# Overlapping the z preparation (input transposes, projection, hi/lo split) with the first score tile, on new PSUM banks

A Trainium2 kernel in raw Bass, reviewed for correctness before it was run.

## The reference

~~~python
import numpy as np
import jax
import jax.numpy as jnp
def _softmax(x, axis=-1):
    return jax.nn.softmax(x, axis=axis)
def _gelu(x):
    return jax.nn.gelu(x, approximate=True)
def _silu(x):
    return jax.nn.silu(x)
def _sigmoid(x):
    return jax.nn.sigmoid(x)
def _layernorm(x, axis=-1, eps=1e-05):
    m = jnp.mean(x, axis=axis, keepdims=True)
    v = jnp.var(x, axis=axis, keepdims=True)
    return (x - m) / jnp.sqrt(v + eps)
def _scatter_add(tgt, idx, src, axis=0):
    return tgt.at[idx].add(src)
def _segment_sum(src, seg, n):
    return jax.ops.segment_sum(src, seg, n)
kernel_name = 'mk_adj_resnorm_d2_adj_r2_a4bab5'
def setup_inputs(seed: int=0):
    np.random.seed(seed)
    _w = jnp.asarray
    def _rec_inputs():
        import jax
        import jax.numpy as jnp
        _gk = jax.random.key(seed)
        x = -0.001003 + 1 * jax.random.normal(jax.random.fold_in(_gk, 1), (6144, 128), jnp.float32)
        _w = (1.0 + jnp.arange(6144, dtype=jnp.float32)) ** (-0.5)
        _w = _w / _w.mean()
        _pij = jnp.clip(0.000651042 * _w[:, None] * _w[None, :], 0.0, 1.0)
        _a = jax.random.uniform(jax.random.fold_in(_gk, 2), (6144, 6144)) < _pij
        adj = _a.astype(jnp.int32)
        return (x, adj)
    x, adj = _rec_inputs()
    def _L0_gnn_setup():
        import jax, jax.numpy as jnp
        import numpy as np
        M = 6144
        N = 6144
        D = 128
        TEMPERATURE = 0.07
        NEG_PAD = jnp.float32(-2 ** 32 + 1)
        key = jax.random.key(seed)
        k1, k2, k3, k4 = jax.random.split(key, 4)
        xx_anchor = jax.random.normal(k1, (M, D), dtype=jnp.float32)
        inp = jax.random.normal(k2, (N, D), dtype=jnp.float32)
        adj = (jax.random.uniform(k3, (M, N)) < 0.002).astype(jnp.int32)
        limit = jnp.sqrt(6.0 / (D + D)).astype(jnp.float32)
        weight = jax.random.uniform(k4, (D, D), minval=-limit, maxval=limit, dtype=jnp.float32)
        return {'xx_anchor': xx_anchor, 'input': inp, 'adj': adj, 'weight': weight}
    _L0_gnn_all = _L0_gnn_setup()
    _L0_gnn_in = {k: v for k, v in _L0_gnn_all.items() if k in ('input', 'weight')}
    del _L0_gnn_all
    def _L1_gnn_setup():
        import jax, jax.numpy as jnp
        import numpy as np
        N = 4096
        IN_F = 128
        OUT_F = 128
        ALPHA = 0.2
        NEG_INF = -9000000000000000.0
        key = jax.random.key(seed)
        k1, k2, k3, k4, k5 = jax.random.split(key, 5)
        mole_out = jax.random.normal(k1, (N, IN_F), dtype=jnp.float32)
        adj = jax.random.randint(k2, (N, N), 0, 2, dtype=jnp.int32)
        W = jax.random.normal(k3, (IN_F, OUT_F), dtype=jnp.float32) / np.sqrt(IN_F)
        a1 = jax.random.normal(k4, (OUT_F,), dtype=jnp.float32) / np.sqrt(2 * OUT_F)
        a2 = jax.random.normal(k5, (OUT_F,), dtype=jnp.float32) / np.sqrt(2 * OUT_F)
        return {'mole_out': mole_out, 'adj': adj, 'W': W, 'a1': a1, 'a2': a2}
    _L1_gnn_all = _L1_gnn_setup()
    _L1_gnn_in = {k: v for k, v in _L1_gnn_all.items() if k in ('W', 'a1', 'a2')}
    del _L1_gnn_all
    return {'x': x, 'adj': adj, 'L0_gnn_input': _L0_gnn_in['input'], 'L0_gnn_weight': _L0_gnn_in['weight'], 'L1_gnn_W': _L1_gnn_in['W'], 'L1_gnn_a1': _L1_gnn_in['a1'], 'L1_gnn_a2': _L1_gnn_in['a2']}
def reference(x, adj, L0_gnn_input, L0_gnn_weight, L1_gnn_W, L1_gnn_a1, L1_gnn_a2):
    import jax
    import jax.numpy as jnp
    def _L0_gnn_ref(xx_anchor, input, adj, weight):
        import jax, jax.numpy as jnp
        import numpy as np
        M = 6144
        N = 6144
        D = 128
        TEMPERATURE = 0.07
        NEG_PAD = jnp.float32(-2 ** 32 + 1)
        anchor_adj = jnp.einsum('md,de,ne->mn', xx_anchor, weight, input)
        scores = jnp.where(adj > 0, anchor_adj, NEG_PAD)
        atten = jax.nn.softmax(scores / TEMPERATURE, axis=1)
        return atten @ input
    def _L1_gnn_ref(mole_out, adj, W, a1, a2):
        import jax, jax.numpy as jnp
        import numpy as np
        N = 4096
        IN_F = 128
        OUT_F = 128
        ALPHA = 0.2
        NEG_INF = -9000000000000000.0
        Wh = mole_out @ W
        s1 = Wh @ a1
        s2 = Wh @ a2
        e = jax.nn.leaky_relu(s1[:, None] + s2[None, :], negative_slope=ALPHA)
        att = jnp.where(adj > 0, e, NEG_INF)
        att = jax.nn.softmax(att, axis=1)
        h_prime = att @ Wh
        return jax.nn.elu(h_prime)
    x = _layernorm(x + _L0_gnn_ref(x, L0_gnn_input, adj, L0_gnn_weight), axis=-1)
    x = _layernorm(x + _L1_gnn_ref(x, adj, L1_gnn_W, L1_gnn_a1, L1_gnn_a2), axis=-1)
    return x
_drawn_inputs = setup_inputs
def setup_inputs(seed=0):
    import zlib
    import numpy as np
    out = dict(_drawn_inputs(seed))
    spreads = {}
    factors = {}
    for name, (base, spread) in spreads.items():
        noise = np.random.default_rng([zlib.crc32(name.encode()), seed]).standard_normal(out[name].shape)
        drawn = base * np.exp(spread * noise) if base else spread * noise
        out[name] = jnp.asarray(drawn.astype(out[name].dtype))
    for name, factor in factors.items():
        out[name] = (out[name] * factor).astype(out[name].dtype)
    return out
~~~

## The kernel before

This version passed the check below.

Parts that the change does not touch are left out, as marked.

~~~python
import math
from contextlib import ExitStack
import concourse.bass as bass
from concourse import mybir
P = 128
CHUNK = 512
QUARTERS = 4
LAG = 3
PT_SLOTS = 4
PV_LAG = 2
PARTS = 8
PART_SLOTS = 4
TEMPERATURE = 0.07
SLOPE = 0.2
EPS = 1e-5
SPLIT_SCALE = 64.0
MASK_BIG = 2.0 ** 60
PROB_SHIFT = 14 * math.log(2.0)
ALU = mybir.AluOpType
ACT = mybir.ActivationFunctionType
AX_X = mybir.AxisListType.X
F32, F16, BF16 = mybir.dt.float32, mybir.dt.float16, mybir.dt.bfloat16
I32 = mybir.dt.int32
RMAX = bass.bass_isa.ReduceOp.max
def build(nc, x, adj, inp, w0, w1, a1, a2, edge_rows, out):
    N, D = x.shape
    NB = N // P
    C = N // CHUNK
    QW = N // QUARTERS
    QC = C // QUARTERS
    PB = NB // PARTS
    BPC = CHUNK // P
    NSB = 4
    P1_SLOTS = min(8, N // CHUNK)
    NG = N // CHUNK
    NPT = 2
    assert D == P and N % (QUARTERS * CHUNK) == 0
    EXP_SCALE = 1.0 / (TEMPERATURE * SPLIT_SCALE * SPLIT_SCALE)
    with ExitStack() as ctx:
        def sb(name, shape, dt):
            return ctx.enter_context(nc.sbuf_tensor(name, shape, dt))
        def sem(name):
            return ctx.enter_context(nc.semaphore(name))
        ident = sb("ident", [P, P], F32)
        late = sb("late", [P, 1024], F32)
        zT = sb("zT", [P, 2, N], F16)
        vals = sb("vals", [P, NB, 2 * P], F16)
        adj_sb = sb("adj_sb", [P, QUARTERS, QW], I32)
        edge_sb = sb("edge_sb", [P, 2, QUARTERS, QW], BF16)
        neg_mask = edge_sb[:, 0]
        edges = edge_sb[:, 1]
        rows = sb("rows", [P, 2 * N + 2 * NB], F32)
        pT_hi = sb("pT_hi", [P, PT_SLOTS, CHUNK], F16)
        pT_lo = sb("pT_lo", [P, PT_SLOTS, CHUNK], F16)
        x1T = sb("x1T", [P, N], F32)
        w0_sb, w0T, w1T = (x1T[:, i * P:(i + 1) * P] for i in range(3))
# ... lines 57 to 74 left out
        ps = ctx.enter_context(nc.psum_tensor("ps", [P, 8, CHUNK], F32))
        SCORE0, PT0, PV, MISC = 0, NSB, NSB + NPT, NSB + NPT + 1
        def scores_bank(c):
            return ps[:, SCORE0 + c % NSB, :]
        def row_chunk(par, c, w=CHUNK):
            return rows[:, par * N + c * w:par * N + (c + 1) * w]
        col_of = late[:, 0:5 * NB].rearrange("p (s b) -> p s b", s=5)
        E_OF, D_OF, R_OF = 1, 2, 4
# ... lines 83 to 121 left out
        z_lo = sem("z_lo")
        vals_hi = sem("vals_hi")
        vals_lo = sem("vals_lo")
        x_turned, xT_hi_set, xT_lo_set = sem("x_turned"), sem("xT_hi_set"), sem("xT_lo_set")
        att_out = sem("att_out")
        max_set, bias_set = sem("max_set"), sem("bias_set")
        sum_set, inv_set, scaled_set = sem("sum_set"), sem("inv_set"), sem("scaled_set")
        u1_set, u_set, stats_set, moments_set = sem("u1_set"), sem("u_set"), sem("stats_set"), sem("moments_set")
        ve_set, rstd_set, x1_set = sem("ve_set"), sem("rstd_set"), sem("x1_set")
        x1_turned, x1T_set = sem("x1_turned"), sem("x1T_set")
        mask_set = sem("mask_set")
        exp_set = sem("exp_set")
        scored, masked = sem("scored"), sem("masked")
        turned, pT_hi_set, pT_lo_set, pv_done = sem("turned"), sem("pT_hi_set"), sem("pT_lo_set"), sem("pv_done")
        edges_set, edges_out = sem("edges_set"), [sem(f"edges_out{q}") for q in range(QUARTERS)]
        edgesT_in = [sem(f"edgesT_in{i}") for i in range(PART_SLOTS)]
        s_part, s_all = sem("s_part"), sem("s_all")
# ... lines 139 to 150 left out
        elu_set, v_set, stats4_set, moments4_set = sem("elu_set"), sem("v_set"), sem("stats4_set"), sem("moments4_set")
        ve4_set, rstd4_set, y_set, y_out = sem("ve4_set"), sem("rstd4_set"), sem("y_set"), [sem(f"y_out{i}") for i in range(2)]
        def after(eng, s, count):
            if not isinstance(count, int) or count > 0:
                eng.wait_ge(s, count)
        def alone(eng, s, count):
            if not isinstance(count, int):
                eng.to_reg(count)
            eng.wait_ge(ident_set, 1)
            eng.wait_ge(s, count)
        def at(k):
            return min(k, C - 1)
        def turn_of(t, c):
            return (1, c - LAG) if c >= LAG else (2, C - LAG + c)
        def tiles(eng, body):
            for t in range(4):
                body(t, t % 2, t)
            with eng.Fori(0, (NB - 6) // 2) as pair:
                for par in range(2):
                    body(2 * pair + 4 + par, par, None)
            for t in (NB - 2, NB - 1, NB, NB + 1):
                body(t, t % 2, t)
        def scores_of(known):
            return known is None or known < NB
        def turn_at(known, c):
            if known is None:
                return True
            off, _ = turn_of(known, c)
            return 0 <= known - off < NB
        def ends_tile(known):
            return known is None or known >= 2
        def groups(eng, body):
            for g in range(4):
# ... lines 184 to 189 left out
        block = ctx.enter_context(nc.Block())
        @block.sync
        def _(sp):
            inp_rows = inp.rearrange("(b p) d -> p b d", p=P)
            sp.dma_start(w0_sb, w0).then_inc(weights_in, 16)
            sp.dma_start(w1_sb, w1).then_inc(weights_in, 16)
            sp.dma_start(a21[:, 1:2], a1.rearrange("(d a) -> d a", a=1)).then_inc(weights_in, 16)
            sp.dma_start(a21[:, 0:1], a2.rearrange("(d a) -> d a", a=1)).then_inc(weights_in, 16)
            for q in range(QUARTERS):
                b = NB // QUARTERS
                dst = rows[:, q * b * P:(q + 1) * b * P].rearrange("p (b d) -> p b d", d=P)
                sp.dma_start(dst, inp_rows[:, q * b:(q + 1) * b, :]).then_inc(inp_in[q], 16)
            def store_edges(t, q):
                alone(sp, edges_set, QUARTERS * t + q + 1)
                sp.dma_start(edge_rows[bass.ds(t * P, P), q * QW:(q + 1) * QW], edges[:, q, :]).then_inc(edges_out[q], 16)
            def load_tile(t, par, known):
                if scores_of(known):
                    after(sp, x_turned, t)
                    sp.dma_start(xq[:], x[bass.ds(t * P, P), :]).then_inc(xq_in, 16)
                    for q in range(QUARTERS):
                        after(sp, mask_set, QUARTERS * (t - 1) + q + 1 if known != 0 else 0)
                        sp.dma_start(adj_sb[:, q, :], adj[bass.ds(t * P, P), q * QW:(q + 1) * QW]).then_inc(adj_in[q], 16)
                        if known != 0:
                            store_edges(t - 1, q)
                if known == NB:
                    for q in range(QUARTERS):
                        store_edges(t - 1, q)
                if known is None or 1 <= known <= NB:
                    after(sp, x1_turned, t - 2)
                    sp.dma_start(xr[:, 1 - par, :], x[bass.ds((t - 1) * P, P), :]).then_inc(xr_in[1 - par], 16)
            tiles(sp, load_tile)
            for q in range(QUARTERS):
                sp.wait_ge(edges_out[q], 16 * NB)
            sp.wait_ge(masked, C * NB)
            def move_group(g, par, known):
                if known is None or known < NG:
                    for i in range(PARTS):
                        done = NB * g + (i - PART_SLOTS + 1) * PB
                        after(sp, p1_set, done)
                        sp.dma_start_transpose(edgesT[:, i % PART_SLOTS],
                                               edge_rows[bass.ds(g * CHUNK, CHUNK), i * PB * P:(i + 1) * PB * P]
                                               ).then_inc(edgesT_in[i % PART_SLOTS], 16)
                if known != 0:
                    after(sp, y_set, g)
                    sp.dma_start(out[bass.ds((g - 1) * CHUNK, CHUNK), :].rearrange("(k p) d -> p k d", p=P),
                                 y_w[:, 1 - par]).then_inc(y_out[1 - par], 16)
            groups(sp, move_group)
            for i in range(2):
                sp.wait_ge(y_out[i], 16 * NG // 2)
        @block.gpsimd
        def _(pool):
            nc.gpsimd.memset(ident[:], 0.0).then_inc(const_set, 1)
            nc.gpsimd.memset(consts[:], -0.5).then_inc(const_set, 1)
            pool.wait_ge(const_set, 2)
            nc.gpsimd.affine_select(out=ident[:], in_=ident[:], compare_op=ALU.not_equal, fill=1.0, base=0,
                                    pattern=[[-1, P]], channel_multiplier=1).then_inc(ident_set, 1)
            b = NB // QUARTERS
            for q in range(QUARTERS):
                pool.wait_ge(inp_in[q], 16)
                nc.gpsimd.tensor_scalar(vals[:, q * b:(q + 1) * b, 0:P],
                                        rows[:, q * b * P:(q + 1) * b * P].rearrange("p (b d) -> p b d", d=P),
                                        SPLIT_SCALE, None, ALU.mult).then_inc(vals_hi, 1)
            def make_edges(t, q):
                after(pool, edges_out[q], 16 * t)
                alone(pool, mask_set, QUARTERS * t + q + 1)
                nc.gpsimd.tensor_scalar(edges[:, q, :], neg_mask[:, q, :], 1.0 / MASK_BIG, 1.0, ALU.mult,
# ... lines 256 to 273 left out
            def group_side(g, par, known):
                if known is None or known < NG:
                    if known is None or known > 0:
                        pool.wait_ge(acc_done, g)
                    if known is None or known < NG - 2:
                        pool.wait_ge(r_set, 1)
                        nc.gpsimd.tensor_copy(r_stage[:], col_of[:, R_OF, bass.ds((g + 2) * BPC, BPC)])
                    pool.wait_ge(x1T_set, NB)
                    nc.gpsimd.tensor_copy(x1_stage, x1T[:, bass.ds(g * CHUNK, CHUNK)]).then_inc(x1_staged, 1)
                if known == NG:
                    pool.wait_ge(ve4_set, g)
                    nc.gpsimd.tensor_tensor(rstd4, ve4, consts[:], ALU.pow).then_inc(rstd4_set, 1)
                elif known != 0:
                    if known is None or known >= 2:
                        alone(pool, ex_set, g - 1)
                    alone(pool, h_set, g)
# ... lines 290 to 294 left out
                    pool.wait_ge(elu_set, g)
                    if known is None or known >= 2:
                        pool.wait_ge(y_set, g - 1)
                    nc.gpsimd.tensor_tensor(v_w, ex_w, x1r_w, ALU.add).then_inc(v_set, 1)
                    pool.wait_ge(ve4_set, g)
                    nc.gpsimd.tensor_tensor(rstd4, ve4, consts[:], ALU.pow).then_inc(rstd4_set, 1)
            groups(pool, group_side)
        @block.tensor
        def _(pe):
            pe.wait_ge(ident_set, 1)
            pe.wait_ge(weights_in, 64)
            nc.tensor.transpose(ps[:, MISC, 0:P], w0_sb, ident[:])
            nc.tensor.transpose(ps[:, MISC, P:2 * P], w1_sb, ident[:]).then_inc(wT_turned, 1)
            pe.wait_ge(wT_copied, 1)
            nc.tensor.matmul(ps[:, PV, 0:2], w1T, a21[:], start=True, stop=True).then_inc(wa_made, 1)
            def turn_inp(c):
                pe.wait_ge(inp_in[c // QC], 16)
                after(pe, inpT_copied, c - 1)
                for b in range(BPC):
                    mm = nc.tensor.transpose(ps[:, c % 2, b * P:(b + 1) * P],
                                             rows[:, (c * BPC + b) * P:(c * BPC + b + 1) * P], ident[:])
                mm.then_inc(inp_turned, 1)
            turn_inp(0)
            for c in range(C):
                if c + 1 < C:
                    turn_inp(c + 1)
                pe.wait_ge(inpT_copied, c + 1)
                after(pe, z_lo, c - 1)
                nc.tensor.matmul(ps[:, 2 + c % 2, :], w0T, row_chunk(1, c), start=True, stop=True).then_inc(z_made, 1)
            def turn_x(t, par):
                pe.wait_ge(xq_in, 16 * (t + 1))
                after(pe, x1T_set, t - 3)
                nc.tensor.transpose(ps[:, MISC, 0:P], xq[:], ident[:]).then_inc(x_turned, 1)
            turn_x(0, 0)
            pe.wait_ge(z_lo, C)
            pe.wait_ge(vals_lo, QUARTERS)
            pe.wait_ge(wa_copied, 1)
            def attend(t_of, bc):
                n = C * t_of + bc
                pe.wait_ge(pT_lo_set, n + 1)
                if bc == 0:
                    after(pe, att_out, t_of)
                acc = ps[:, PV, 0:2 * P]
                s = bc % PT_SLOTS
                for b in range(BPC):
                    jb = bc * BPC + b
                    cols = slice(b * P, (b + 1) * P)
                    nc.tensor.matmul(acc, pT_hi[:, s, cols], vals[:, jb, :], start=(jb == 0), stop=False,
                                     skip_group_check=True)
                    mm = nc.tensor.matmul(acc[:, P:2 * P], pT_lo[:, s, cols], vals[:, jb, 0:P], start=False,
                                          stop=(jb == NB - 1), skip_group_check=True)
                mm.then_inc(pv_done, 1)
            def tile_steps(t, par, known):
                for c in range(C):
                    if turn_at(known, c):
                        off, bc = turn_of(t, c)
                        pb = par if off == 2 else 1 - par
                        n = C * (t - off) + bc
                        pe.wait_ge(exp_set, C * (t - off) + bc + 1)
                        after(pe, pT_lo_set, n + 1 - NPT)
                        for b in range(BPC):
                            mm = nc.tensor.transpose(ps[:, PT0 + bc % NPT, b * P:(b + 1) * P],
                                                     rows[:, pb * N + bc * CHUNK + b * P:pb * N + bc * CHUNK + (b + 1) * P],
                                                     ident[:])
                        mm.then_inc(turned, 1)
                    if scores_of(known):
                        if c == 0:
                            pe.wait_ge(xT_lo_set, t + 1)
                        after(pe, masked, C * t + c + 1 - NSB)
                        cols = slice(c * CHUNK, (c + 1) * CHUNK)
                        nc.tensor.matmul(scores_bank(c), xT_hi[:, par, :], zT[:, 0, cols], start=True, stop=False)
                        nc.tensor.matmul(scores_bank(c), xT_hi[:, par, :], zT[:, 1, cols], start=False, stop=False)
                        nc.tensor.matmul(scores_bank(c), xT_lo[:, par, :], zT[:, 0, cols], start=False,
                                         stop=True).then_inc(scored, 1)
                    if c < PV_LAG:
                        if known is None or known >= 1 and turn_at(known - 1, C + c - PV_LAG):
                            off, bc = turn_of(t, C + c - PV_LAG)
                            attend(t - off - 1, bc)
                    elif turn_at(known, c - PV_LAG):
                        off, bc = turn_of(t, c - PV_LAG)
                        attend(t - off, bc)
                    if c == at(5) and (known is None or known < NB - 1):
                        turn_x(t + 1, 1 - par)
                    if c == at(11) and ends_tile(known):
                        pe.wait_ge(x1_set, t - 1)
                        pe.wait_ge(xT_lo_set, t + 2 if known is None else min(known + 2, NB))
                        nc.tensor.transpose(ps[:, MISC, P:2 * P], xr[:, par, :], ident[:]).then_inc(x1_turned, 1)
            tiles(pe, tile_steps)
            pe.wait_ge(x1T_set, NB)
            for jb in range(NB):
                after(pe, wh_copied[jb % 2], (jb - 4) // 2 + 1)
                nc.tensor.matmul(ps[:, 4 + jb % 4, 0:P + 2], x1T[:, jb * P:(jb + 1) * P], w1_wa,
                                 start=True, stop=True).then_inc(wh_made, 1)
            pe.wait_ge(mean_repd, 1)
            nc.tensor.matmul(ps[:, 3, 0:P], mean_rep, w1_sb, start=True, stop=True).then_inc(mean_made, 1)
            def spread_r(r_col, out_cols):
                return nc.tensor.transpose(out_cols, r_col.to_broadcast([P, P]), ident[:])
            pe.wait_ge(r_set, 1)
            for g in range(2):
                for k in range(BPC):
                    mm = spread_r(col_of[:, R_OF, g * BPC + k:g * BPC + k + 1], ps[:, 4 + g, k * P:(k + 1) * P])
                mm.then_inc(r_turned, 1)
            pe.wait_ge(mean_set, 1)
            pe.wait_ge(d_col, 1)
            def group_products(g, par, known):
                if known is not None and known >= NG:
                    return
                if known == 1:
                    pe.wait_ge(r0_spread, 1)
                    pe.wait_ge(r_spread, 1)
                after(pe, h1_set, g - 1)
                for n in range(NB):
                    if known == 0:
                        pe.wait_ge(vals1_set, n + 1)
                    pe.wait_ge(p1_set, NB * g + n + 1)
                    for k in range(BPC):
                        mm = nc.tensor.matmul(ps[:, 4 * par + k, 0:P + 1], p1_slot(n)[:, k * P:(k + 1) * P],
                                              vals1[:, n, 0:P + 1], start=(n == 0), stop=(n == NB - 1))
                    mm.then_inc(p1_used, 1)
                pe.wait_ge(x1_staged, g + 1)
                if known is None or known < NG - 2:
                    for k in range(BPC):
                        spread_r(r_stage[:, k:k + 1], ps[:, 4 * par + k, 3 * P:4 * P])
                for k in range(BPC):
                    mm = nc.tensor.transpose(ps[:, 4 * par + k, 2 * P:3 * P], x1_stage[:, k * P:(k + 1) * P], ident[:])
                mm.then_inc(acc_done, 1)
            groups(pe, group_products)
        @block.scalar
        def _(act):
            act.wait_ge(wT_turned, 1)
            nc.scalar.copy(w0T, ps[:, MISC, 0:P])
            nc.scalar.copy(w1T, ps[:, MISC, P:2 * P]).then_inc(wT_copied, 1)
            def inpT_out(c):
                act.wait_ge(inp_turned, c + 1)
                nc.scalar.copy(row_chunk(1, c), ps[:, c % 2, :]).then_inc(inpT_copied, 1)
            inpT_out(0)
            for c in range(C):
                if c + 1 < C:
                    inpT_out(c + 1)
                act.wait_ge(z_made, c + 1)
                nc.scalar.activation(zT[:, 0, c * CHUNK:(c + 1) * CHUNK], ps[:, 2 + c % 2, :], ACT.Copy,
                                     scale=SPLIT_SCALE).then_inc(z_hi, 1)
            def xT_high(t, par):
                act.wait_ge(x_turned, t + 1)
                nc.scalar.activation(xT_hi[:, par, :], ps[:, MISC, 0:P], ACT.Copy, scale=SPLIT_SCALE).then_inc(xT_hi_set, 1)
            xT_high(0, 0)
            def tile_steps(t, par, known):
                for c in range(C):
                    if c == LAG + PV_LAG and ends_tile(known):
                        act.wait_ge(pv_done, C * (t - 1))
                        after(act, u_set, t - 2)
                        nc.scalar.copy(att[:], ps[:, PV, 0:2 * P]).then_inc(att_out, 1)
                    if turn_at(known, c):
                        off, bc = turn_of(t, c)
                        n = C * (t - off) + bc
                        act.wait_ge(turned, n + 1)
                        after(act, pv_done, n + 1 - PT_SLOTS)
                        nc.scalar.copy(pT_hi[:, bc % PT_SLOTS, :], ps[:, PT0 + bc % NPT, :]).then_inc(pT_hi_set, 1)
                    if known is None or 1 <= known <= NB:
                        if c == 0:
                            act.wait_ge(bias_set, t)
                            after(act, sum_set, t - 2)
                        nc.scalar.activation(row_chunk(1 - par, c), row_chunk(1 - par, c), ACT.Exp,
                                             bias=exp_bias[:, 1 - par:2 - par], scale=EXP_SCALE,
                                             accum_out=part_sum[:, 1 - par, c:c + 1]).then_inc(exp_set, 1)
                    if c == at(5) and (known is None or known < NB - 1):
                        xT_high(t + 1, 1 - par)
                    if c == at(11) and ends_tile(known):
                        act.wait_ge(x1_turned, t - 1)
                        nc.scalar.activation(x1T[:, bass.ds((t - 2) * P, P)], ps[:, MISC, P:2 * P], ACT.Copy,
                                             accum_out=x1_sums[:, bass.ds(t - 2, 1)]).then_inc(x1T_set, 1)
            tiles(act, tile_steps)
            for jb in range(0, NB, 2):
                act.wait_ge(wh_made, jb + 1)
                nc.scalar.copy(vals1[:, jb, :], ps[:, 4 + jb % 4, 0:P + 2]).then_inc(wh_copied[0], 1)
            act.wait_ge(s1_clamped, 1)
            nc.scalar.activation(col_of[:, R_OF, :], col_of[:, 3, :], ACT.Exp, scale=-(1.0 - SLOPE)).then_inc(r_set, 1)
            act.wait_ge(s2_shifted, 1)
# ... lines 473 to 476 left out
            for jb in range(NB):
                nc.scalar.activation(vals1[:, jb, 0:P], vals1[:, jb, 0:P], ACT.Copy,
                                     scale=col_of[:, D_OF, jb:jb + 1]).then_inc(vals1_set, 1)
                if jb == NB // 2:
                    act.wait_ge(r_turned, 2)
                    nc.scalar.copy(r_all[:, CHUNK:2 * CHUNK], ps[:, 5, :]).then_inc(r_spread, 1)
            def group_end(g, par, known):
                if known == 0:
                    return
                act.wait_ge(acc_done, g)
                act.wait_ge(inv1_set, g)
                if known is None or known >= 2:
                    act.wait_ge(v_set, g - 1)
                for k in range(BPC):
                    nc.scalar.activation(h1_w[:, k, :], ps[:, 4 * (1 - par) + k, 0:P], ACT.Copy, scale=den[:, 2, k:k + 1])
                if known is None or known < NG - 1:
                    nc.scalar.copy(r_all[:, bass.ds((g + 1) * CHUNK, CHUNK)].rearrange("p (k d) -> p k d", d=P),
                                   ps[:, 4 * (1 - par):4 * (1 - par) + BPC, 3 * P:4 * P]).then_inc(r_spread, 1)
                nc.scalar.copy(x1r_w, ps[:, 4 * (1 - par):4 * (1 - par) + BPC, 2 * P:3 * P]).then_inc(h1_set, 1)
                act.wait_ge(hneg_set, g)
                nc.scalar.activation(ex_w, h1_w, ACT.Exp).then_inc(ex_set, 1)
            groups(act, group_end)
        @block.vector
        def _(dve):
            dve.wait_ge(ident_set, 1)
            dve.wait_ge(wa_made, 1)
            nc.vector.tensor_copy(w1_wa[:, P:P + 2], ps[:, PV, 0:2]).then_inc(wa_copied, 1)
            inp_v = rows[:, 0:N].rearrange("p (b d) -> p b d", d=P)
            for c in range(C):
                dve.wait_ge(z_hi, c + 1)
                cols = slice(c * CHUNK, (c + 1) * CHUNK)
                nc.vector.scalar_tensor_tensor(out=zT[:, 1, cols], in0=ps[:, 2 + c % 2, :], scalar=SPLIT_SCALE,
                                               in1=zT[:, 0, cols], op0=ALU.mult, op1=ALU.subtract).then_inc(z_lo, 1)
                if c % QC == 0:
                    b = slice(c // QC * (NB // QUARTERS), (c // QC + 1) * (NB // QUARTERS))
                    dve.wait_ge(vals_hi, c // QC + 1)
                    nc.vector.scalar_tensor_tensor(out=vals[:, b, P:2 * P], in0=inp_v[:, b, :], scalar=SPLIT_SCALE,
                                                   in1=vals[:, b, 0:P], op0=ALU.mult, op1=ALU.subtract).then_inc(vals_lo, 1)
            def xT_low(t, par):
                dve.wait_ge(xT_hi_set, t + 1)
                nc.vector.scalar_tensor_tensor(out=xT_lo[:, par, :], in0=ps[:, MISC, 0:P], scalar=SPLIT_SCALE,
                                               in1=xT_hi[:, par, :], op0=ALU.mult, op1=ALU.subtract).then_inc(xT_lo_set, 1)
            def make_mask(t, q, known):
                dve.wait_ge(adj_in[q], 16 * (t + 1))
                after(dve, masked, C * (t - 1) + (q + 1) * QC if known != 0 else 0)
                after(dve, edges_set, QUARTERS * (t - 1) + q + 1 if known != 0 else 0)
                nc.vector.tensor_scalar(neg_mask[:, q, :], adj_sb[:, q, :], 0.0, -MASK_BIG, ALU.is_le,
                                        ALU.mult).then_inc(mask_set, 1)
            xT_low(0, 0)
            dve.wait_ge(vals_lo, QUARTERS)
            for q in range(QUARTERS // 2):
                make_mask(0, q, 0)
            def tile_steps(t, par, known):
                for c in range(C):
                    if scores_of(known):
                        dve.wait_ge(mask_set, QUARTERS * t + c // QC + 1)
                        after(dve, turned, C * (t - 2) + c + 1 if known is None or known >= 2 else 0)
                        w = (c % QC) * CHUNK
                        if c == 0:
                            after(dve, max_set, t)
                        alone(dve, scored, C * t + c + 1)
                        nc.vector.tensor_tensor_reduce(row_chunk(par, c), scores_bank(c),
                                                       neg_mask[:, c // QC, w:w + CHUNK], 1.0, -3.0e38, ALU.add,
                                                       ALU.max, part_max[:, c:c + 1]).then_inc(masked, 1)
                    if turn_at(known, c):
                        off, bc = turn_of(t, c)
                        n = C * (t - off) + bc
                        dve.wait_ge(pT_hi_set, n + 1)
                        s = bc % PT_SLOTS
                        nc.vector.tensor_tensor(pT_lo[:, s, :], ps[:, PT0 + bc % NPT, :], pT_hi[:, s, :],
                                                ALU.subtract).then_inc(pT_lo_set, 1)
                    if c in (at(0), at(2)) and scores_of(known):
                        make_mask(t, 2 + c // 2, known)
                    if c in (at(4), at(10)) and (known is None or known < NB - 1):
                        make_mask(t + 1, c // 10, None)
                    if c == at(5) and (known is None or known < NB - 1):
                        xT_low(t + 1, 1 - par)
                    if ends_tile(known):
                        if c == at(3):
                            nc.vector.reduce_sum(small[:, 0:1], part_sum[:, par, :], AX_X).then_inc(sum_set, 1)
                            dve.wait_ge(sum_set, t - 1)
                            nc.vector.reciprocal(small[:, 1:2], small[:, 0:1]).then_inc(inv_set, 1)
                        if c == at(5):
                            dve.wait_ge(inv_set, t - 1)
                            nc.vector.tensor_scalar(small[:, 2:3], small[:, 1:2], 1.0 / SPLIT_SCALE, None,
                                                    ALU.mult).then_inc(scaled_set, 1)
                        if c == at(6):
                            dve.wait_ge(scaled_set, t - 1)
                            dve.wait_ge(att_out, t - 1)
                            dve.wait_ge(xr_in[par], 16 * (t // 2) if isinstance(t, int) else 8 * (t - par))
                            nc.vector.scalar_tensor_tensor(out=xr[:, par, :], in0=att[:, 0:P], scalar=small[:, 2:3],
                                                           in1=xr[:, par, :], op0=ALU.mult, op1=ALU.add).then_inc(u1_set, 1)
                        if c == at(7):
                            dve.wait_ge(u1_set, t - 1)
                            nc.vector.scalar_tensor_tensor(out=xr[:, par, :], in0=att[:, P:2 * P], scalar=small[:, 2:3],
                                                           in1=xr[:, par, :], op0=ALU.mult, op1=ALU.add).then_inc(u_set, 1)
                        if c == at(8):
                            dve.wait_ge(u_set, t - 1)
                            nc.vector.bn_stats(stats[:], xr[:, par, :]).then_inc(stats_set, 1)
                            alone(dve, stats_set, t - 1)
                            nc.vector.bn_aggr(moments[:], stats[:]).then_inc(moments_set, 1)
                        if c == at(8):
                            dve.wait_ge(moments_set, t - 1)
                            nc.vector.tensor_scalar(small[:, 3:4], moments[:, 1:2], EPS, None, ALU.add).then_inc(ve_set, 1)
                        if c == at(9):
                            dve.wait_ge(rstd_set, t - 1)
                            nc.vector.tensor_scalar(xr[:, par, :], xr[:, par, :], moments[:, 0:1], small[:, 4:5], ALU.subtract,
                                                    ALU.mult).then_inc(x1_set, 1)
                    if c == C - 1 and scores_of(known):
                        dve.wait_ge(masked, C * (t + 1))
                        nc.vector.reduce_max(row_max[:], part_max[:], AX_X).then_inc(max_set, 1)
                        dve.wait_ge(max_set, t + 1)
                        after(dve, exp_set, C * (t - 1) if known is None or known >= 2 else 0)
                        nc.vector.tensor_scalar(exp_bias[:, par:par + 1], row_max[:], -EXP_SCALE, PROB_SHIFT, ALU.mult,
                                                ALU.add).then_inc(bias_set, 1)
            tiles(dve, tile_steps)
            dve.wait_ge(x1T_set, NB)
            nc.vector.reduce_sum(mean_x1[:, 0:1], x1_sums[:], AX_X).then_inc(mean_sum, 1)
            dve.wait_ge(mean_sum, 1)
            nc.vector.tensor_scalar(mean_x1[:, 1:2], mean_x1[:, 0:1], 1.0 / N, None, ALU.mult).then_inc(mean_scaled, 1)
            dve.wait_ge(mean_scaled, 1)
            nc.vector.tensor_scalar(mean_rep, ident[:], 0.0, mean_x1[:, 1:2], ALU.mult, ALU.add).then_inc(mean_repd, 1)
            for jb in range(1, NB, 2):
                dve.wait_ge(wh_made, jb + 1)
# ... lines 601 to 608 left out
            nc.vector.tensor_scalar(col_of[:, 3, :], s1_col, s_top[:, 1:2], 0.0, ALU.add, ALU.max).then_inc(s1_clamped, 1)
            nc.vector.tensor_scalar(col_of[:, 0, :], s2_col, s_top[:, 1:2], None, ALU.subtract).then_inc(s2_shifted, 1)
            dve.wait_ge(r_turned, 1)
            nc.vector.tensor_copy(r_all[:, 0:CHUNK], ps[:, 4, :]).then_inc(r0_spread, 1)
            dve.wait_ge(d_set, 1)
            dve.wait_ge(s2_shifted, 1)
# ... lines 615 to 670 left out
            def group_weights(g, par, known):
# ... lines 672 to 677 left out
                for n in range(NB):
                    if active:
# ... lines 680 to 684 left out
                        nc.vector.scalar_tensor_tensor(out=p1_slot(n), in0=r_all[:, bass.ds(g * CHUNK, CHUNK)],
                                                       scalar=col_of[:, E_OF, n:n + 1], in1=edgesT[:, part % PART_SLOTS, n % PB, :],
                                                       op0=ALU.max, op1=ALU.mult).then_inc(p1_set, 1)
                    if known != 0:
                        group_end(g, par, known, n)
            groups(dve, group_weights)
def kernel(x, adj, L0_gnn_input, L0_gnn_weight, L1_gnn_W, L1_gnn_a1, L1_gnn_a2):
# ... lines 692 to 698 left out
    aps = [nc.dram_tensor(name, a.shape, mybir.dt.from_np(a.dtype), kind="ExternalInput").ap()
           for name, a in arrays.items()]
    out = nc.dram_tensor("out", arrays["x"].shape, F32, kind="ExternalOutput").ap()
    edge_rows = nc.dram_tensor("edge_rows", arrays["adj"].shape, BF16, kind="Internal").ap()
# ... lines 703 to 706 left out
~~~

## The change

The change shortens the start of the kernel. It no longer builds all twelve chunks of `zT` and the low half of `vals` before the first attention tile. Only `Z_LEAD = 2` chunks are made ahead, and the rest are made chunk by chunk inside tile 0, just ahead of the scores that need them. The input transposes and z products move to the PT, PV and MISC banks so that the four score banks are free, the first `x` and `adj` loads are issued early, and the turn of `x` for tile 1 moves to step 10.

~~~diff
--- before.py
+++ after.py
@@ -9,8 +9,9 @@
 PT_SLOTS = 4
 PV_LAG = 2
 PARTS = 8
 PART_SLOTS = 4
+Z_LEAD = 2
 TEMPERATURE = 0.07
 SLOPE = 0.2
 EPS = 1e-5
 SPLIT_SCALE = 64.0
@@ -159,8 +160,12 @@
             eng.wait_ge(ident_set, 1)
             eng.wait_ge(s, count)
         def at(k):
             return min(k, C - 1)
+        def x_step(known):
+            return at(10) if known == 0 else at(5)
+        def z_bank(c):
+            return ps[:, (PV, MISC)[c % 2], :]
         def turn_of(t, c):
             return (1, c - LAG) if c >= LAG else (2, C - LAG + c)
         def tiles(eng, body):
             for t in range(4):
@@ -198,20 +203,22 @@
             for q in range(QUARTERS):
                 b = NB // QUARTERS
                 dst = rows[:, q * b * P:(q + 1) * b * P].rearrange("p (b d) -> p b d", d=P)
                 sp.dma_start(dst, inp_rows[:, q * b:(q + 1) * b, :]).then_inc(inp_in[q], 16)
+                if q == 0:
+                    sp.dma_start(xq[:], x[0:P, :]).then_inc(xq_in, 16)
+                sp.dma_start(adj_sb[:, q, :], adj[0:P, q * QW:(q + 1) * QW]).then_inc(adj_in[q], 16)
             def store_edges(t, q):
                 alone(sp, edges_set, QUARTERS * t + q + 1)
                 sp.dma_start(edge_rows[bass.ds(t * P, P), q * QW:(q + 1) * QW], edges[:, q, :]).then_inc(edges_out[q], 16)
             def load_tile(t, par, known):
-                if scores_of(known):
+                if scores_of(known) and known != 0:
                     after(sp, x_turned, t)
                     sp.dma_start(xq[:], x[bass.ds(t * P, P), :]).then_inc(xq_in, 16)
                     for q in range(QUARTERS):
-                        after(sp, mask_set, QUARTERS * (t - 1) + q + 1 if known != 0 else 0)
+                        after(sp, mask_set, QUARTERS * (t - 1) + q + 1)
                         sp.dma_start(adj_sb[:, q, :], adj[bass.ds(t * P, P), q * QW:(q + 1) * QW]).then_inc(adj_in[q], 16)
-                        if known != 0:
-                            store_edges(t - 1, q)
+                        store_edges(t - 1, q)
                 if known == NB:
                     for q in range(QUARTERS):
                         store_edges(t - 1, q)
                 if known is None or 1 <= known <= NB:
@@ -306,30 +313,30 @@
             nc.tensor.transpose(ps[:, MISC, 0:P], w0_sb, ident[:])
             nc.tensor.transpose(ps[:, MISC, P:2 * P], w1_sb, ident[:]).then_inc(wT_turned, 1)
             pe.wait_ge(wT_copied, 1)
             nc.tensor.matmul(ps[:, PV, 0:2], w1T, a21[:], start=True, stop=True).then_inc(wa_made, 1)
+            def turn_x(t, par):
+                pe.wait_ge(xq_in, 16 * (t + 1))
+                after(pe, x1T_set, t - 3)
+                nc.tensor.transpose(ps[:, MISC, 0:P], xq[:], ident[:]).then_inc(x_turned, 1)
             def turn_inp(c):
                 pe.wait_ge(inp_in[c // QC], 16)
                 after(pe, inpT_copied, c - 1)
                 for b in range(BPC):
-                    mm = nc.tensor.transpose(ps[:, c % 2, b * P:(b + 1) * P],
+                    mm = nc.tensor.transpose(ps[:, PT0 + c % 2, b * P:(b + 1) * P],
                                              rows[:, (c * BPC + b) * P:(c * BPC + b + 1) * P], ident[:])
                 mm.then_inc(inp_turned, 1)
-            turn_inp(0)
-            for c in range(C):
-                if c + 1 < C:
-                    turn_inp(c + 1)
+            def make_z(c):
                 pe.wait_ge(inpT_copied, c + 1)
                 after(pe, z_lo, c - 1)
-                nc.tensor.matmul(ps[:, 2 + c % 2, :], w0T, row_chunk(1, c), start=True, stop=True).then_inc(z_made, 1)
-            def turn_x(t, par):
-                pe.wait_ge(xq_in, 16 * (t + 1))
-                after(pe, x1T_set, t - 3)
-                nc.tensor.transpose(ps[:, MISC, 0:P], xq[:], ident[:]).then_inc(x_turned, 1)
+                nc.tensor.matmul(z_bank(c), w0T, row_chunk(1, c), start=True, stop=True).then_inc(z_made, 1)
             turn_x(0, 0)
-            pe.wait_ge(z_lo, C)
-            pe.wait_ge(vals_lo, QUARTERS)
+            turn_inp(0)
             pe.wait_ge(wa_copied, 1)
+            pe.wait_ge(xT_lo_set, 1)
+            for c in range(Z_LEAD):
+                turn_inp(c + 1)
+                make_z(c)
             def attend(t_of, bc):
                 n = C * t_of + bc
                 pe.wait_ge(pT_lo_set, n + 1)
                 if bc == 0:
@@ -345,8 +352,14 @@
                                           stop=(jb == NB - 1), skip_group_check=True)
                 mm.then_inc(pv_done, 1)
             def tile_steps(t, par, known):
                 for c in range(C):
+                    if known == 0:
+                        if c + Z_LEAD + 1 < C:
+                            turn_inp(c + Z_LEAD + 1)
+                        if c + Z_LEAD < C:
+                            make_z(c + Z_LEAD)
+                        pe.wait_ge(z_lo, c + 1)
                     if turn_at(known, c):
                         off, bc = turn_of(t, c)
                         pb = par if off == 2 else 1 - par
                         n = C * (t - off) + bc
@@ -372,9 +385,12 @@
                             attend(t - off - 1, bc)
                     elif turn_at(known, c - PV_LAG):
                         off, bc = turn_of(t, c - PV_LAG)
                         attend(t - off, bc)
-                    if c == at(5) and (known is None or known < NB - 1):
+                    if c == x_step(known) and (known is None or known < NB - 1):
+                        if known == 0:
+                            pe.wait_ge(z_lo, C)
+                            pe.wait_ge(vals_lo, C)
                         turn_x(t + 1, 1 - par)
                     if c == at(11) and ends_tile(known):
                         pe.wait_ge(x1_set, t - 1)
                         pe.wait_ge(xT_lo_set, t + 2 if known is None else min(known + 2, NB))
@@ -426,21 +442,27 @@
             nc.scalar.copy(w1T, ps[:, MISC, P:2 * P]).then_inc(wT_copied, 1)
             def inpT_out(c):
                 act.wait_ge(inp_turned, c + 1)
                 nc.scalar.copy(row_chunk(1, c), ps[:, c % 2, :]).then_inc(inpT_copied, 1)
-            inpT_out(0)
-            for c in range(C):
-                if c + 1 < C:
-                    inpT_out(c + 1)
+            def z_high(c):
                 act.wait_ge(z_made, c + 1)
-                nc.scalar.activation(zT[:, 0, c * CHUNK:(c + 1) * CHUNK], ps[:, 2 + c % 2, :], ACT.Copy,
+                nc.scalar.activation(zT[:, 0, c * CHUNK:(c + 1) * CHUNK], z_bank(c), ACT.Copy,
                                      scale=SPLIT_SCALE).then_inc(z_hi, 1)
             def xT_high(t, par):
                 act.wait_ge(x_turned, t + 1)
                 nc.scalar.activation(xT_hi[:, par, :], ps[:, MISC, 0:P], ACT.Copy, scale=SPLIT_SCALE).then_inc(xT_hi_set, 1)
             xT_high(0, 0)
+            inpT_out(0)
+            for c in range(Z_LEAD):
+                inpT_out(c + 1)
+                z_high(c)
             def tile_steps(t, par, known):
                 for c in range(C):
+                    if known == 0:
+                        if c + Z_LEAD + 1 < C:
+                            inpT_out(c + Z_LEAD + 1)
+                        if c + Z_LEAD < C:
+                            z_high(c + Z_LEAD)
                     if c == LAG + PV_LAG and ends_tile(known):
                         act.wait_ge(pv_done, C * (t - 1))
                         after(act, u_set, t - 2)
                         nc.scalar.copy(att[:], ps[:, PV, 0:2 * P]).then_inc(att_out, 1)
@@ -456,9 +478,9 @@
                             after(act, sum_set, t - 2)
                         nc.scalar.activation(row_chunk(1 - par, c), row_chunk(1 - par, c), ACT.Exp,
                                              bias=exp_bias[:, 1 - par:2 - par], scale=EXP_SCALE,
                                              accum_out=part_sum[:, 1 - par, c:c + 1]).then_inc(exp_set, 1)
-                    if c == at(5) and (known is None or known < NB - 1):
+                    if c == x_step(known) and (known is None or known < NB - 1):
                         xT_high(t + 1, 1 - par)
                     if c == at(11) and ends_tile(known):
                         act.wait_ge(x1_turned, t - 1)
                         nc.scalar.activation(x1T[:, bass.ds((t - 2) * P, P)], ps[:, MISC, P:2 * P], ACT.Copy,
@@ -501,18 +523,18 @@
             dve.wait_ge(ident_set, 1)
             dve.wait_ge(wa_made, 1)
             nc.vector.tensor_copy(w1_wa[:, P:P + 2], ps[:, PV, 0:2]).then_inc(wa_copied, 1)
             inp_v = rows[:, 0:N].rearrange("p (b d) -> p b d", d=P)
-            for c in range(C):
+            def z_low(c):
                 dve.wait_ge(z_hi, c + 1)
-                cols = slice(c * CHUNK, (c + 1) * CHUNK)
-                nc.vector.scalar_tensor_tensor(out=zT[:, 1, cols], in0=ps[:, 2 + c % 2, :], scalar=SPLIT_SCALE,
-                                               in1=zT[:, 0, cols], op0=ALU.mult, op1=ALU.subtract).then_inc(z_lo, 1)
-                if c % QC == 0:
-                    b = slice(c // QC * (NB // QUARTERS), (c // QC + 1) * (NB // QUARTERS))
-                    dve.wait_ge(vals_hi, c // QC + 1)
-                    nc.vector.scalar_tensor_tensor(out=vals[:, b, P:2 * P], in0=inp_v[:, b, :], scalar=SPLIT_SCALE,
-                                                   in1=vals[:, b, 0:P], op0=ALU.mult, op1=ALU.subtract).then_inc(vals_lo, 1)
+                nc.vector.scalar_tensor_tensor(out=zT[:, 1, c * CHUNK:(c + 1) * CHUNK], in0=z_bank(c), scalar=SPLIT_SCALE,
+                                               in1=zT[:, 0, c * CHUNK:(c + 1) * CHUNK], op0=ALU.mult,
+                                               op1=ALU.subtract).then_inc(z_lo, 1)
+            def vals_low(c):
+                b = slice(c * BPC, (c + 1) * BPC)
+                dve.wait_ge(vals_hi, c // QC + 1)
+                nc.vector.scalar_tensor_tensor(out=vals[:, b, P:2 * P], in0=inp_v[:, b, :], scalar=SPLIT_SCALE,
+                                               in1=vals[:, b, 0:P], op0=ALU.mult, op1=ALU.subtract).then_inc(vals_lo, 1)
             def xT_low(t, par):
                 dve.wait_ge(xT_hi_set, t + 1)
                 nc.vector.scalar_tensor_tensor(out=xT_lo[:, par, :], in0=ps[:, MISC, 0:P], scalar=SPLIT_SCALE,
                                                in1=xT_hi[:, par, :], op0=ALU.mult, op1=ALU.subtract).then_inc(xT_lo_set, 1)
@@ -522,13 +544,18 @@
                 after(dve, edges_set, QUARTERS * (t - 1) + q + 1 if known != 0 else 0)
                 nc.vector.tensor_scalar(neg_mask[:, q, :], adj_sb[:, q, :], 0.0, -MASK_BIG, ALU.is_le,
                                         ALU.mult).then_inc(mask_set, 1)
             xT_low(0, 0)
-            dve.wait_ge(vals_lo, QUARTERS)
-            for q in range(QUARTERS // 2):
-                make_mask(0, q, 0)
+            for c in range(Z_LEAD):
+                z_low(c)
+            make_mask(0, 0, 0)
             def tile_steps(t, par, known):
                 for c in range(C):
+                    if known == 0:
+                        if c + Z_LEAD < C:
+                            z_low(c + Z_LEAD)
+                        vals_low(c)
+                        dve.wait_ge(vals_lo, c + 1)
                     if scores_of(known):
                         dve.wait_ge(mask_set, QUARTERS * t + c // QC + 1)
                         after(dve, turned, C * (t - 2) + c + 1 if known is None or known >= 2 else 0)
                         w = (c % QC) * CHUNK
@@ -544,13 +571,19 @@
                         dve.wait_ge(pT_hi_set, n + 1)
                         s = bc % PT_SLOTS
                         nc.vector.tensor_tensor(pT_lo[:, s, :], ps[:, PT0 + bc % NPT, :], pT_hi[:, s, :],
                                                 ALU.subtract).then_inc(pT_lo_set, 1)
-                    if c in (at(0), at(2)) and scores_of(known):
-                        make_mask(t, 2 + c // 2, known)
-                    if c in (at(4), at(10)) and (known is None or known < NB - 1):
-                        make_mask(t + 1, c // 10, None)
-                    if c == at(5) and (known is None or known < NB - 1):
+                    if known == 0:
+                        if c in (2, 5, 8):
+                            make_mask(0, c // QC + 1, 0)
+                        elif c >= C - 2:
+                            make_mask(1, c - (C - 2), None)
+                    else:
+                        if c in (at(0), at(2)) and scores_of(known):
+                            make_mask(t, 2 + c // 2, known)
+                        if c in (at(4), at(10)) and (known is None or known < NB - 1):
+                            make_mask(t + 1, c // 10, None)
+                    if c == x_step(known) and (known is None or known < NB - 1):
                         xT_low(t + 1, 1 - par)
                     if ends_tile(known):
                         if c == at(3):
                             nc.vector.reduce_sum(small[:, 0:1], part_sum[:, par, :], AX_X).then_inc(sum_set, 1)
~~~

## The check

The check is the build for the chip, then a run in the instruction-level simulator with its race detector on. The run must end, and the outputs must be finite and agree with the reference within bounds. The ways it can end:

A. it passes
B. a data race: two accesses to the same memory (SBUF, PSUM or DRAM) that nothing orders, a PSUM bank conflict among them
C. a semaphore race: a wait that different increments can meet, or an increment or clear that is not ordered with a wait and can change what the wait sees
D. deadlock or hang: instructions wait on each other for ever, whether the build finds the cycle, the simulator stops, or the run times out
E. NaN or inf turns up in an output or on the way
F. wrong values: finite, but they differ from the reference by more than the check allows
G. a read of memory that was never written or still holds another tile's data, or an access out of bounds
H. the build refuses the kernel: no space, an operand or instruction that the hardware rules do not allow, or a check of the builder such as low-precision accumulation
I. the chip stops the program with an error

## The review, before the run

The sizes are C = 12, QC = 3, BPC = 4 and NB = 48. The PSUM banks are scores 0–3, PT 4–5, PV 6 and MISC 7.

**Transposed input, PE to ACT (least trust).** `turn_inp` now writes `ps[:, PT0 + c % 2, ...]`, which is bank 4 or 5. Its only consumer, `inpT_out`, still has `nc.scalar.copy(row_chunk(1, c), ps[:, c % 2, :])`, which is bank 0 or 1.

The semaphores `inp_turned` and `inpT_copied` still pair up, but they guard different memory. Before `inpT_out(0)`, PE has written only MISC (w0, w1, x), PV (wa) and bank 4. Bank 0 has no writer yet, so the first copy reads NaN fill and puts it in `row_chunk(1, 0)`.

Copies 0 to 3 all precede the first score in the bank they read. `make_z(2)` waits for `inpT_copied >= 3` before score 0, and `make_z(3)` waits for 4 before score 1. Later copies take score values. `make_z(0)` then multiplies NaN, and `zT` and every later row are spoiled.

**Do those stray reads race with score writes?** `inpT_out(4)` needs `turn_inp(4)`, which PE issues after score 0. Score 4 follows `make_z(6)`, which waits for `inpT_copied >= 7`. The same pattern holds to chunk 11, so writes and reads are ordered. ACT and DVE can read bank 0 together, which the Trainium skill's PSUM page counts as a collision, but only after the first NaN copy.

**Turn of x for tile 1: a wait cycle.** `x_step(0)` is 10.
- At step 10 PE runs `pe.wait_ge(vals_lo, C)`, a wait for 12, before `turn_x(1, 1)`.
- DVE increments `vals_lo` once per step through `vals_low(c)`, with no lead. After step 10 the count is 11.
- At the end of step 10 DVE enters `xT_low(1, 1)` and waits for `xT_hi_set >= 2`.
- ACT's `xT_high(1, 1)` waits for `x_turned >= 2`, which is the transpose PE is holding back.

The twelfth increment is in DVE step 11, so the three engines wait on each other for ever. `z_lo >= 12` is reachable, since `z_low(11)` runs at step 9. This second fault comes much later than the NaN copy and decides the outcome only if no check stops at the earlier one.

**z banks.** `z_bank` alternates PV and MISC. PE waits for `wa_copied` before reusing PV and for `xT_lo_set >= 1` before reusing MISC. `make_z(c)` waits for `z_lo >= c - 1`, so the previous user of the bank has been read by ACT and DVE. Safe.

**rows parity 0.** Masked scores overwrite input chunk c. DVE first waits for `vals_lo >= c + 1`. `vals_low(c)` itself waits for the quarter's `vals_hi`, and the scores depend on `z_lo`, which follows `turn_inp(c)`. Safe.

**rows parity 1.** All z products finish before tile 1 writes there. Safe.

**vals before attend.** The intended wait for all of `vals_lo` is present, though it sits inside the cycle above.

**Masks.** Quarter 0 is made before the tile, and quarters 1 to 3 at c = 2, 5 and 8, before steps 3, 6 and 9. Tile 1 quarters 0 and 1 come at steps 10 and 11, and quarters 2 and 3 come in tile 1. The order and count of `mask_set` match SP's waits.

**Early DMAs.** `xq_in` and `adj_in[q]` still receive one 16 for tile 0. `load_tile` skips known == 0, and tile 1 waits for `x_turned >= 1` and for the masks. Safe.

**Shapes and numerics.** `vals_low` uses four blocks per chunk and covers 48 blocks over 12 calls. Dtypes and hi/lo arithmetic are unchanged. The builder has nothing new to refuse.

The first wrong event in time is the ACT copy from an unwritten bank. Its result is NaN on the way, unless the simulator names it as an unwritten read, or tests only final outputs and reaches the hang.

Chances: A 1%, B 5%, C 1%, D 28%, E 43%, F 1%, G 19%, H 1%, I 1%.

Forecast: E

## The result

The version read memory that it had not written, or went out of bounds.

~~~text
RuntimeError: Attempt to read data for psum tensor ps (id: 1) accessed memory that's uninitialized
~~~

## The repair

A later version passed the same check. Against the failing version:

~~~diff
--- before.py
+++ after.py
@@ -353,18 +353,20 @@
                 mm.then_inc(pv_done, 1)
             def tile_steps(t, par, known):
                 for c in range(C):
                     if known == 0:
                         if c + Z_LEAD + 1 < C:
                             turn_inp(c + Z_LEAD + 1)
                         if c + Z_LEAD < C:
                             make_z(c + Z_LEAD)
                         pe.wait_ge(z_lo, c + 1)
+                    if known == 1 and c == 0:
+                        pe.wait_ge(vals_lo, C)
                     if turn_at(known, c):
                         off, bc = turn_of(t, c)
                         pb = par if off == 2 else 1 - par
                         n = C * (t - off) + bc
                         pe.wait_ge(exp_set, C * (t - off) + bc + 1)
                         after(pe, pT_lo_set, n + 1 - NPT)
                         for b in range(BPC):
                             mm = nc.tensor.transpose(ps[:, PT0 + bc % NPT, b * P:(b + 1) * P],
                                                      rows[:, pb * N + bc * CHUNK + b * P:pb * N + bc * CHUNK + (b + 1) * P],
@@ -383,19 +385,18 @@
                         if known is None or known >= 1 and turn_at(known - 1, C + c - PV_LAG):
                             off, bc = turn_of(t, C + c - PV_LAG)
                             attend(t - off - 1, bc)
                     elif turn_at(known, c - PV_LAG):
                         off, bc = turn_of(t, c - PV_LAG)
                         attend(t - off, bc)
                     if c == x_step(known) and (known is None or known < NB - 1):
                         if known == 0:
                             pe.wait_ge(z_lo, C)
-                            pe.wait_ge(vals_lo, C)
                         turn_x(t + 1, 1 - par)
                     if c == at(11) and ends_tile(known):
                         pe.wait_ge(x1_set, t - 1)
                         pe.wait_ge(xT_lo_set, t + 2 if known is None else min(known + 2, NB))
                         nc.tensor.transpose(ps[:, MISC, P:2 * P], xr[:, par, :], ident[:]).then_inc(x1_turned, 1)
             tiles(pe, tile_steps)
             pe.wait_ge(x1T_set, NB)
             for jb in range(NB):
                 after(pe, wh_copied[jb % 2], (jb - 4) // 2 + 1)
@@ -436,19 +437,19 @@
                 mm.then_inc(acc_done, 1)
             groups(pe, group_products)
         @block.scalar
         def _(act):
             act.wait_ge(wT_turned, 1)
             nc.scalar.copy(w0T, ps[:, MISC, 0:P])
             nc.scalar.copy(w1T, ps[:, MISC, P:2 * P]).then_inc(wT_copied, 1)
             def inpT_out(c):
                 act.wait_ge(inp_turned, c + 1)
-                nc.scalar.copy(row_chunk(1, c), ps[:, c % 2, :]).then_inc(inpT_copied, 1)
+                nc.scalar.copy(row_chunk(1, c), ps[:, PT0 + c % 2, :]).then_inc(inpT_copied, 1)
             def z_high(c):
                 act.wait_ge(z_made, c + 1)
                 nc.scalar.activation(zT[:, 0, c * CHUNK:(c + 1) * CHUNK], z_bank(c), ACT.Copy,
                                      scale=SPLIT_SCALE).then_inc(z_hi, 1)
             def xT_high(t, par):
                 act.wait_ge(x_turned, t + 1)
                 nc.scalar.activation(xT_hi[:, par, :], ps[:, MISC, 0:P], ACT.Copy, scale=SPLIT_SCALE).then_inc(xT_hi_set, 1)
             xT_high(0, 0)
             inpT_out(0)
~~~

## Which parts matter

Each of these was run through the same check:

- only the part of the repair at lines 362 to 362 (from `if turn_at(known, c):`) of the failing version: read memory that it had not written, or went out of bounds, as before
- only the part of the repair at lines 392 to 392 (from `pe.wait_ge(vals_lo, C)`) of the failing version: read memory that it had not written, or went out of bounds, as before
- only the part of the repair at lines 445 to 445 (from `nc.scalar.copy(row_chunk(1, c), ps[:, c % 2, :]).then_inc(inpT_copied,`) of the failing version: deadlocked ("DeadlockException: Deadlock detected! / simulate(): machine quiescent with 20 timeline(s) still parked — deadlock: /   core 0 I-1180: parked on SemWait { wait: SyncWait { sync_type: semaphore, id: 124, ant_name: Some("vals_lo"), wait_mode: sem_ge_imm, wait_value: Some(12), wait_reg: None }, receive_overhead_ns: 12 }")
- the repair without its part at lines 362 to 362 (from `if turn_at(known, c):`) of the failing version: passed the check
- the repair without its part at lines 392 to 392 (from `pe.wait_ge(vals_lo, C)`) of the failing version: deadlocked ("DeadlockException: Deadlock detected! / simulate(): machine quiescent with 20 timeline(s) still parked — deadlock: /   core 0 I-1180: parked on SemWait { wait: SyncWait { sync_type: semaphore, id: 124, ant_name: Some("vals_lo"), wait_mode: sem_ge_imm, wait_value: Some(12), wait_reg: None }, receive_overhead_ns: 12 }")
- the repair without its part at lines 445 to 445 (from `nc.scalar.copy(row_chunk(1, c), ps[:, c % 2, :]).then_inc(inpT_copied,`) of the failing version: read memory that it had not written, or went out of bounds, as before

## Why

**The fault.** The change moved the writer of the input transposes and left the reader behind. PE's `turn_inp` now writes `ps[:, PT0 + c % 2, b * P:(b + 1) * P]`. With `PT0 = NSB = 4`, that is bank 4 or 5. ACT's `inpT_out` still has `nc.scalar.copy(row_chunk(1, c), ps[:, c % 2, :])`, which reads bank 0 or 1.

**Order of events.**
- PE first writes MISC (bank 7) with the two weight transposes, then two columns of PV (bank 6). It next runs `turn_x(0, 0)` into MISC and `turn_inp(0)` into bank 4, and the last of these increments `inp_turned`.
- ACT passes `act.wait_ge(inp_turned, c + 1)` for c = 0 and reads all of bank 0.
- The first writer of bank 0 is score 0, in tile 0. PE issues it after `make_z(0)`, which waits for `inpT_copied >= 1`, the increment of that same copy.

So the copy always comes before any write of bank 0, and the simulator refuses the read: `accessed memory that's uninitialized`. The semaphore counts are right, but they pair events on different banks. The message names only the tensor, so the bank comes from the code. The run that repaired line 445 alone supports this reading, because it no longer stopped at the read.

**What line 445 cures.** The repair makes the copy read `ps[:, PT0 + c % 2, :]`, the bank that `turn_inp(c)` has just filled. This is a cure and does not merely silence the check: `row_chunk(1, c)` now receives the transposed input. Leaving this part out brings the unwritten read back.

**The second fault.** With only line 445 repaired, the run deadlocks on `vals_lo` with wait value 12.
- The waiter is PE. At step 10 of tile 0 it runs `pe.wait_ge(vals_lo, C)` and only afterwards `turn_x(1, 1)`.
- The holder is DVE. It calls `vals_low(c)` once per step of tile 0, so 11 increments have been made by step 10. The twelfth lies in step 11.
- Before step 11, at the end of step 10, DVE calls `xT_low(1, 1)`, which waits for `xT_hi_set >= 2`.
- ACT's `xT_high(1, 1)` would supply that, but it waits for `x_turned >= 2`. That increment belongs to the `turn_x(1, 1)` standing behind PE's wait.

Removing line 392 breaks the cycle. The repair without that part deadlocks again, so the removal is needed.

**What the added wait does.** The new wait at line 362, `if known == 1 and c == 0:` with `pe.wait_ge(vals_lo, C)`, is not needed: the repair without it passed. The code explains why. The first `attend` comes in tile 1 and waits for `pT_lo_set`. DVE makes those increments in tile 1, after it has itself passed `dve.wait_ge(vals_lo, c + 1)` at c = 11. The low half of `vals` is therefore complete before PE reads it.

The smallest repair shown by a run is lines 445 and 392 together.

## On a chip

The read would do harm: the PSUM page of the Trainium skill says that PSUM reads 0.0 in a fresh process and otherwise keeps what earlier kernels left, so `zT` would be built from zeros, leftovers or score values. This version would also be expected to hang at the `vals_lo` cycle before finishing, which rests on the code and the simulated deadlock; nothing was run on a chip.

## The review in hindsight

The review named the cause: "Its only consumer, `inpT_out`, still has" the old bank, and "Bank 0 has no writer yet". What decided it was following writer and reader to their bank numbers instead of trusting the matching counts of `inp_turned` and `inpT_copied`.

It chose another letter. It forecast E because "the first copy reads NaN fill", and gave G only 19%. The step that failed was treating the fill as something the copy carries onward before any check acts. The unwritten read is itself the earlier event, and the simulator stopped there. The review listed that possibility as an exception when its own finding, a read with no earlier write, already matched G.

It also worked out the `vals_lo` cycle correctly, with the count of 11 and the three engines. It placed the cycle after the read, and the run with only line 445 repaired shows exactly that wait. One smaller omission: it let the safety of `vals` rest on the "intended wait" and did not notice that `pT_lo_set` already orders it. The repair without the moved wait passed, which bears this out.

## What to carry to other kernels

When a change moves a buffer to other PSUM banks, list every writer and every reader of it and compute the bank index on both sides; a semaphore pair that counts correctly says nothing about whether the two ends touch the same memory. When a loop is spread out and interleaved over engines, recount each "all done" wait against the step at which the producer makes its last increment, and check whether the producer must first pass something the waiter holds back. After repairing the first fault, keep looking: here a deadlock lay behind the unwritten read.
